# A change to a kernel

A Trainium2 kernel in raw Bass. Each change is traced through the code before it is run; then its result is given, and at the end why.

## The inputs

The reference program's inputs, by name, type and shape:

~~~text
x: float32 [4, 1024, 1024]
fside_BxSxS_0: float32 [4, 1024, 1024]
cond_512: float32 [4, 256]
L0_cond_w: float32 [1024]
L0_cond_u: float32 [1024]
L0_ffn_workspace: float32 [16, 1024]
L0_ffn_compete_w: float32 [16, 1024]
L0_ffn_compete_b: float32 [16]
L0_ffn_write_w: float32 [1024, 1024]
L0_ffn_write_b: float32 [1024]
L0_ffn_in_proj_w: float32 [3072, 1024]
L0_ffn_in_proj_b: float32 [3072]
L0_ffn_out_proj_w: float32 [1024, 1024]
L0_ffn_out_proj_b: float32 [1024]
L0_ffn_ig_w: float32 [1, 1024]
L0_ffn_ig_b: float32 [1]
L0_ffn_norm_pre_w: float32 [1024]
L0_ffn_norm_post_w: float32 [1024]
~~~

## The kernel

This version passes the check below. Parts that the changes do not touch are left out, as marked.

~~~python
import concourse.bass as bass
from concourse import mybir
from contextlib import ExitStack
fp32 = mybir.dt.float32
bf16 = mybir.dt.bfloat16
ALU = mybir.AluOpType
ACT = mybir.ActivationFunctionType
AXX = mybir.AxisListType.X
P = 128
B, T, C = 4, 1024, 1024
TD = 256
S, K = 16, 4
H = C // 64
NC = C // P
NT = B * NC
BS = B * S
HS = H * S
HP = H // 2
Q = 4
TQ = T // Q
EXP_CAP = 10686474581524.463
ER_CAP = 2.0 ** 62
BIG = 3.0e38
SCALE = 0.125
def wait(eng, sem, count):
    if not (isinstance(count, int) and count <= 0):
        eng.wait_ge(sem, count)
# ... lines 28 to 34 stand in the diff
        for p in range(2):
            body(j * 2 + p, p)
    for n in range(NT - 2, NT + lag):
        body(n, n % 2)
def build(nc, xT, kT, x, cond, w_cols, u_cols, work_t, cw_cols, npre_cols, cb_col, wr_T, wr_b, wq, wk_T,
          wv_T, bq_cols, bk_cols, bv_cols, wo_T, wo_b, npost, out):
    with ExitStack() as ctx:
        def sb(name, shape, dt=fp32):
            return ctx.enter_context(nc.sbuf_tensor(name, shape, dt))
        def sem(name):
            return ctx.enter_context(nc.semaphore(name))
        x0T_d = nc.dram_tensor("x0T_scratch", [NT, P, T], fp32).ap()
        x1T_d = nc.dram_tensor("x1T_scratch", [NT, P, C], fp32).ap()
        A_d = nc.dram_tensor("A_scratch", [B, HP, P, NC * 32], fp32).ap()
        Bm_d = nc.dram_tensor("B_scratch", [B, 2, P, C], fp32).ap()
        sb_d = nc.dram_tensor("score_bias_scratch", [B, HP, 32], fp32).ap()
        xres = sb("xres", [P, NT, NC, P])
        ident = sb("ident", [P, P])
        cwz = sb("cwz", [P, NC, 32])
        cws = sb("cws", [P, 2, 32])
        sumsq_w = sb("sumsq_w", [P, 32])
        fold = sb("fold", [P, S])
        rows = sb("rows", [P, P])
        ones_row, head0_row = rows[0:1, :], [rows[64:65, :], rows[96:97, :]]
        tiny = sb("tiny", [P, 4])
        decay = sb("decay", [P, B, NC])
        gain = sb("gain", [P, B, NC])
        ucol = sb("ucol", [P, NT])
        wcol = sb("wcol", [P, NT])
        small = sb("small", [P, 32])
        cbcol = sb("cbcol", [BS, 1])
        bqc = sb("bqc", [P, HP])
        bkc = sb("bkc", [P, HP])
        bvc = sb("bvc", [P, HP])
        nprec = sb("nprec", [P, NC])
        top8 = sb("top8", [BS, 24])
        hstat = sb("hstat", [P, 4])
        work = sb("work", [P, 18944])
        def cut(at, n):
            return work[:, at:at + n]
        banks = [ctx.enter_context(nc.psum_tensor(f"bank{i}", [P, 2 * 512], fp32)) for i in range(4)]
        cin = sem("const_in")
# ... lines 77 to 92 stand in the diff
                nc.gpsimd.memset(fold[:], 0.0).then_inc(c_id, 1)
                nc.gpsimd.memset(ones_row, 1.0).then_inc(c_id, 1)
                pool.wait_ge(c_id, 3)
                nc.gpsimd.affine_select(out=ident[:], in_=ident[:], compare_op=ALU.not_equal, fill=1.0, base=0,
                                        pattern=[[-1, P]], channel_multiplier=1).then_inc(c_id, 1)
                for q in range(Q):
                    nc.gpsimd.affine_select(out=fold[:], in_=fold[:], compare_op=ALU.not_equal, fill=1.0,
                                            base=-32 * q, pattern=[[-1, S]], channel_multiplier=1).then_inc(c_id, 1)
                    pool.wait_ge(c_id, 5 + q)
            @block.vector
            def _(dve):
                n = [0]
                def step(ins):
                    n[0] += 1
                    ins.then_inc(c_dve, 1)
                    dve.wait_ge(c_dve, n[0])
                step(nc.vector.memset(tiny[:, 0:1], -1e-8))
                step(nc.vector.memset(tiny[:, 1:2], 1e-8))
                step(nc.vector.memset(tiny[:, 2:4], 1e-6))
                step(nc.vector.memset(cwz[:], 0.0))
                step(nc.vector.memset(sumsq_w[:], 0.0))
                step(nc.vector.memset(sumsq_w[:, S:S + 1], 1.0))
                step(nc.vector.memset(head0_row[0], 0.0))
                step(nc.vector.memset(head0_row[0].rearrange("o (b r) -> o b r", b=B)[:, :, 0:S], 1.0))
                step(nc.vector.memset(top8[:, 8:16], BIG))
                dve.wait_ge(cin, 9 * 16)
                step(nc.vector.tensor_reduce(small[:, 0:4], condb.rearrange("p (b d) -> p b d", b=B), AXX, ALU.add))
                step(nc.vector.tensor_tensor(cwz[:, :, 0:S], cwraw.rearrange("p (c s) -> p c s", c=NC),
                                             nprec[:].rearrange("p (c o) -> p c o", o=1).broadcast_to([P, NC, S]),
                                             ALU.mult))
                dve.wait_ge(c_act, 3)
                step(nc.vector.tensor_scalar(small[:, 8:12], small[:, 4:8], 1.0, None, ALU.add))
                step(nc.vector.reciprocal(small[:, 12:16], small[:, 8:12]))
                step(nc.vector.tensor_scalar(small[:, 16:20], small[:, 12:16], 0.5, 0.5, ALU.mult, ALU.add))
                step(nc.vector.tensor_scalar(small[:, 20:24], small[:, 12:16], 0.2, 0.8, ALU.mult, ALU.add))
                half = small[:, 16:20].rearrange("p (b o) -> p b o", o=1).broadcast_to([P, B, NC])
                g4 = small[:, 20:24].rearrange("p (b o) -> p b o", o=1).broadcast_to([P, B, NC])
                step(nc.vector.tensor_tensor(decay[:], wcol[:].rearrange("p (b c) -> p b c", b=B), half, ALU.mult))
                step(nc.vector.tensor_copy(gain[:], g4))
                step(nc.vector.memset(head0_row[1], 0.0))
                step(nc.vector.memset(head0_row[1].rearrange("o (b r) -> o b r", b=B)[:, :, 0:S], 1.0))
            @block.scalar
            def _(act):
                nc.scalar.preload_act_table_set("natural_log_exp_and_others")
                act.wait_ge(cin, 9 * 16)
                nc.scalar.activation(wcol[:], wcol[:], ACT.Exp).then_inc(c_act, 1)
                act.wait_ge(c_act, 1)
# ... lines 140 to 147 stand in the diff
        eur = cut(6144, T)
        delta = [cut(1024 * i, T) for i in (7, 8)]
        nf = cut(10240, T)
        nb = cut(11264, T)
        den = [cut(1024 * i, T) for i in (12, 13)]
        db = cut(14336, T)
        x0T = cut(15360, T)
        sq = cut(16384, T)
        lgacc = cut(17408, B * TQ).rearrange("p (b t) -> p b t", b=B)
# ... lines 157 to 169 stand in the diff
        df_ok, db_ok, nf_ok, nb_ok = csem("df_ok"), csem("db_ok"), csem("nf_ok"), csem("nb_ok")
        dv_ok, sum1_ok, den_ok = csem("dv_ok"), csem("sum1_ok"), csem("den_ok")
        l1_ok, guard_ok, l2_ok, s_ok, y_ok = csem("l1_ok"), csem("guard_ok"), csem("l2_ok"), csem("s_ok"), csem("y_ok")
        num_ok, x0_ok, sq_ok, cws_ok = csem("num_ok"), csem("x0_ok"), csem("sq_ok"), csem("cws_ok")
        nat_ok, nat_ev, lg_ok, lg_add = csem("nat_ok"), csem("nat_ev"), csem("lg_ok"), csem("lg_add")
        dv_used, lg_zero = csem("dv_used"), csem("lg_zero")
# ... lines 176 to 189 stand in the diff
                        wait(sp, x0_ok, n - 1)
                        sp.dma_start(x0T_d[n - 2, :, :], x0T).then_inc(x0_out, 16)
                over_tiles(sp, body, 2)
                sp.wait_ge(x0_out, 16 * NT)
            @block.scalar
            def _(act):
                act.wait_ge(c_dve, 19)
                def exps(n, p):
                    wait(act, k_in[p], (n // 2 + 1) * 16)
                    wait(act, ek_ok, n)
                    nc.scalar.activation(ekr, kbuf[p], ACT.Exp).then_inc(ek_raw, 1)
                    wait(act, delta_ok, n)
                    nc.scalar.activation(eur, kbuf[p], ACT.Exp, bias=ucol[:, bass.ds(n, 1)]).then_inc(eu_raw, 1)
# ... lines 203 to 213 stand in the diff
                        wait(act, den_ok, n)
                        d = den[1 - p]
                        nc.scalar.activation(d, d, ACT.Relu, bias=tiny[:, 0:1]).then_inc(guard_ok, 1)
                        wait(act, guard_ok, n)
                        nc.scalar.activation(d, d, ACT.Ln, bias=tiny[:, 1:2]).then_inc(l2_ok, 1)
# ... lines 219 to 224 stand in the diff
                        wait(act, s_ok, n)
                        nc.scalar.activation(den[1 - p], den[1 - p], ACT.Exp, scale=-1.0).then_inc(y_ok, 1)
                    if exists(n - 2):
                        wait(act, nat_ok, n - 1)
                        nc.scalar.activation(xres[:, n - 2, :, :].rearrange("p a c -> p (a c)"), ps_nat[:, :],
                                             ACT.Copy).then_inc(nat_ev, 1)
                over_tiles(act, body, 2)
            @block.vector
            def _(dve):
                nc.vector.memset(lgacc, 0.0).then_inc(lg_zero, 1)
# ... lines 235 to 241 stand in the diff
                        nc.vector.tensor_tensor(ekv, ek, kbuf[p], ALU.mult).then_inc(ekv_ok, 1)
                        wait(dve, eu_raw, n + 1)
# ... lines 244 to 255 stand in the diff
                        nc.vector.tensor_tensor_scan(nb[:, ::-1], dec, ekv[:, ::-1], 0.0, ALU.mult, ALU.add)\
                            .then_inc(nb_ok, 1)
                        wait(dve, er_raw, n + 1)
                        nc.vector.tensor_scalar(rbuf[p], rbuf[p], ER_CAP, None, ALU.min).then_inc(er_ok, 1)
                    if exists(n - 2):
                        wait(dve, lg_ok, n - 1)
                        if isinstance(n, int) and n == 2:
                            dve.wait_ge(lg_zero, 1)
# ... lines 264 to 278 stand in the diff
                def body(n, p):
                    if exists(n):
                        wait(pool, delta_ok, n + 1)
                        nc.gpsimd.tensor_tensor(kbuf[p], delta[p], kbuf[p], ALU.mult).then_inc(dv_ok, 1)
                    if exists(n - 1):
                        wait(pool, l1_ok, n)
                        wait(pool, l2_ok, n)
                        nc.gpsimd.tensor_tensor(den[1 - p], den[1 - p], rbuf[1 - p], ALU.add).then_inc(s_ok, 1)
                    if exists(n):
                        wait(pool, df_ok, n + 1)
                        wait(pool, db_ok, n + 1)
                        nc.gpsimd.tensor_tensor(den[p], den[p], db, ALU.add).then_inc(sum1_ok, 1)
                        wait(pool, sum1_ok, n + 1)
                        nc.gpsimd.tensor_tensor(den[p], den[p], delta[p], ALU.add).then_inc(den_ok, 1)
                over_tiles(pool, body, 1)
            @block.tensor
# ... lines 295 to 300 stand in the diff
                        wait(pe, lg_add, n - 2)
                        for k, (w, v) in enumerate(((cws[:, p, :], x0T), (sumsq_w[:], sq))):
                            for q in range(Q):
                                last = nc.tensor.matmul(ps_lg[32 * q:32 * q + 32, 0:TQ], w,
# ... lines 305 to 327 stand in the diff
        lgT, repl, ew = cut(10240, 1032), cut(11272, 1032), cut(12304, T)
        WTz = cut(8192, 1024).rearrange("p (t b s) -> p t b s", t=NC, b=B)
        Xb = cut(9216, C)
        XbT = cut(14336, NC * BS).rearrange("p (c s) -> p c s", c=NC)
        wbb, tsum = cut(14848, CH), cut(15360, CH)
        nat = [cut(14336, CH), cut(14848, CH)]
        kkz = cut(8192, 1024).rearrange("p (h b s) -> p h b s", h=HP, b=B)
        vvz = cut(9216, 1024).rearrange("p (h b s) -> p h b s", h=HP, b=B)
        stageA = [cut(14336 + 512 * i, 512) for i in range(4)]
        stageB = [cut(8192, 1024)[64 * i:64 * i + 64, :] for i in (0, 1)]
        Amat = cut(10240, 4096).rearrange("p (i h x) -> p i h x", i=2, h=HP)
        Bmat = [cut(at, 2048).rearrange("p (i x) -> p i x", i=2) for at in (14336, 0)]
        sbias = sb("sbias", [P, 2, HS])
        bias_in = [sem("score_bias_in_0"), sem("score_bias_in_1")]
        lognat = cut(16384, NC * BS).rearrange("p (t x) -> p t x", t=NC)
        wsT = cut(16384, NC * BS).rearrange("p (c x) -> p c x", c=NC)
        ws, npb = cut(16896, CH), cut(17920, C)
        brows = cut(17408, CH)
        sbrow, obrow = [brows[0:1, :], brows[32:33, :]], [brows[64:65, :], brows[96:97, :]]
        head_sems, tail_sems = {}, {}
        def stage_sem(held, name):
            if name not in held:
                held[name] = sem(name)
            return held[name]
        def load_bias(sp, t, b):
            wait(sp, bias_in[t], 16 * b)
            sp.dma_start(sbias[:, b % 2, :], sb_d[b:b + 1, :, :].rearrange("o h r -> o (h r)").broadcast_to([P, HS]))\
                .then_inc(bias_in[t], 16)
        xTb = [cut(2048 + 1024 * i, 1024).rearrange("p (c t) -> p c t", c=NC) for i in (0, 1)]
        xT_in = [[sem(f"xT_in_{t}_even"), sem(f"xT_in_{t}_odd")] for t in range(2)]
        def load_x(sp, t, b, tc, m, p):
            if t == 0:
                src = x0T_d[b * NC:(b + 1) * NC, :, bass.ds(tc * P, P)].rearrange("c p t -> p c t")
            else:
                src = x1T_d[m, :, :].rearrange("p (c t) -> p c t", c=NC)
            sp.dma_start(xTb[p], src).then_inc(xT_in[t][p], 16)
        def head(t):
            def hsem(name):
                return stage_sem(head_sems, f"head_{name}")
            c_in, st_s = hsem("rows_in"), hsem("bias_out")
            w_in = [hsem(f"weights_in_{i}") for i in range(3)]
            st_a = [hsem(f"A_out_{i}") for i in range(4)]
            st_b = [hsem("B_out_even"), hsem("B_out_odd")]
            if t == 0:
                lgt_ps, nat_rstd, nat_ln, lognat_ok = (
                    hsem(x) for x in ("lgt_ps", "nat_rstd", "nat_ln", "lognat_ok"))
            lgT_ps, lgT_ok, dtop, sel_ok, repl_ok = (hsem(x) for x in ("lgT_ps", "lgT_ok", "top", "sel", "repl"))
            e4_ok, e_ok, mask_ok, w_ok, wt_ps = (hsem(x) for x in ("e4", "e", "mask", "W", "WT_ps"))
            wtz0, wtz_ok, xb_ps, xb_a, xb_d = (hsem(x) for x in ("WTz0", "WTz", "Xb_ps", "Xb_act", "Xb_dve"))
            xbt_ps, xbt_ok, wr_ps, t1_ok, t2_ok = (hsem(x) for x in ("XbT_ps", "XbT", "write_ps", "t1", "t2"))
            ssq_ok, ln_ok, rs_ok, ws_ok, wst_ps = (hsem(x) for x in ("ssq", "ln", "rstd", "ws", "wsT_ps"))
            wsT_ok, kk_ps, kz, kk_ok, vv_ps, vv_ok = (hsem(x) for x in ("wsT", "kk_ps", "kkz0", "kk", "vv_ps", "vv"))
            ss_ps, kn_ok, vn_ok, kt_ps, vt_ps = (hsem(x) for x in ("ssq_ps", "kk_nat", "vv_nat", "kkT_ps", "vvT_ps"))
            prod_ps, ev_a, ev_d, sb_ps, sb_ok = (hsem(x) for x in ("prod_ps", "ev_act", "ev_dve", "sb_ps", "sb"))
            psA, psB, psX, ps3 = banks[0], banks[1], banks[3], banks[2]
            psC, psK = ps3[:, 0:512], ps3[:, 512:1024]
            psW, psT = psB[:, 0:512], psB[:, 512:1024]
            def prod(i):
                return banks[(0, 3)[i % 2] if i < HP else (0, 3, 1, 2)[i % 4]]
            def wait_product(eng, i, copies=3):
                if i >= 0:
                    eng.wait_ge(ev_d if i % 2 else ev_a,
                                2 * (i // 2 + 1) if i < HP else HP + 3 * ((i - HP) // 2) + copies)
            with nc.Block() as block:
                @block.sync
                def _(sp):
                    def piece(slot, w, i):
                        sp.dma_start(ring[slot], w[:, 4 * i:4 * i + 4, :]).then_inc(w_in[slot], 16)
                    piece(0, wr_T, 0)
                    piece(1, wr_T, 1)
                    if t == 0:
                        sp.wait_ge(lgt_ps, 1)
                        for h in range(2):
                            half = slice(CH * h, CH * h + CH)
                            sp.dma_start(obrow[h], wo_b[half].rearrange("(o c) -> o c", o=1)).then_inc(c_in, 16)
                            sp.dma_start(ws[64 * h:64 * h + 64, :], work_t[:, half]).then_inc(c_in, 16)
                        sp.dma_start(npb, npost.rearrange("(o c) -> o c", o=1).broadcast_to([P, C])).then_inc(c_in, 16)
                    for h in range(2):
                        sp.dma_start(wbb[64 * h:64 * h + 64, :], wr_b[CH * h:CH * h + CH]
                                     .rearrange("(o c) -> o c", o=1).broadcast_to([BS, CH])).then_inc(c_in, 16)
# ... lines 408 to 440 left out
                def _(pe):
                    if t == 0:
                        for i in range(2 * B):
                            last = nc.tensor.transpose(psA[:, i * P:(i + 1) * P],
                                                       lgacc[:, i // 2, (i % 2) * P:(i % 2 + 1) * P], ident[:])
                        last.then_inc(lgt_ps, 1)
                        pe.wait_ge(lognat_ok, B)
                    for c in range(NC):
                        last = nc.tensor.transpose(psB[0:BS, c * P:(c + 1) * P], lognat[:, c, :], ident[:])
                    last.then_inc(lgT_ps, 1)
                    pe.wait_ge(w_ok, 1)
                    for c in range(NC):
                        last = nc.tensor.transpose(psC[:, c * BS:(c + 1) * BS], ew[0:BS, c * P:(c + 1) * P],
                                                   ident[0:BS, 0:BS])
                    last.then_inc(wt_ps, 1)
                    pe.wait_ge(wtz_ok, 1)
                    for c in range(NC):
                        for h in range(2):
                            for b in range(B):
                                last = nc.tensor.matmul(
                                    psX[32 * b:32 * b + 32, 512 * h:512 * h + 512], WTz[:, c, b, :],
                                    xres[:, b * NC + 4 * h:b * NC + 4 * h + 4, c, :],
                                    start=(c == 0), stop=(c == NC - 1), skip_group_check=True)
                    last.then_inc(xb_ps, 1)
                    pe.wait_ge(xb_a, 1)
                    pe.wait_ge(xb_d, 1)
                    for c in range(NC):
                        last = nc.tensor.transpose(psA[:, c * P:(c + 1) * P], Xb[:, c * P:(c + 1) * P], ident[:])
                    last.then_inc(xbt_ps, 1)
                    pe.wait_ge(xbt_ok, 1)
                    def project(ps, xT, i, slot, done):
                        for c in range(4 * i, 4 * i + 4):
                            for q in range(Q):
                                last = nc.tensor.matmul(
                                    ps[32 * q:32 * q + 32, :], xT[:, c, 32 * (q % 2):32 * (q % 2) + 32],
                                    ring[slot][:, c % 4, CH * (q // 2):CH * (q // 2) + CH],
                                    start=(c == 0), stop=(c == NC - 1), skip_group_check=True)
                        last.then_inc(done, 1)
                    def unfold(ps, src, done):
                        for j in range(4):
                            last = nc.tensor.transpose(ps[:, j * P:(j + 1) * P], src[:, j * P:(j + 1) * P], ident[:])
                        last.then_inc(done, 1)
# ... lines 483 to 486 left out
                    for h in range(2):
                        for k in range(2):
                            last = nc.tensor.matmul(psT[64 * h:64 * h + 64, 0:1], ident[:, 64 * k:64 * k + 64],
                                                    hstat[:, 0:1], start=(k == 0), stop=(k == 1),
                                                    skip_group_check=True)
                    last.then_inc(ss_ps, 1)
# ... lines 493 to 505 left out
                    for hp in range(HP):
                        r0 = 32 * (hp // 4)
                        last = nc.tensor.matmul(psK[r0:r0 + 1, hp % 4 * P:(hp % 4 + 1) * P], bqc[:, hp:hp + 1],
                                                kkz[:, hp, :, :], start=True, stop=True)
                    last.then_inc(sb_ps, 1)
                    pe.wait_ge(vn_ok, 1)
                    unfold(psW, nat[1], vt_ps)
                    for i in range(2 * HP):
# ... lines 514 to 521 left out
                        if i < HP:
                            for c in range(NC):
                                last = nc.tensor.matmul(ps[:, c * P:(c + 1) * P],
                                                        ring[slot][:, hp % 4, c * P:(c + 1) * P], kkz[:, hp, :, :],
                                                        start=True, stop=True)
                        else:
                            pe.wait_ge(vv_ok, 4)
                            for h in range(2):
                                cols = slice(512 * h, 512 * h + 512)
                                last = nc.tensor.matmul(ps[:, cols], vvz[:, hp, :, :], ring[slot][:, hp % 4, cols],
                                                        start=True, stop=(hp > 0))
                                if hp == 0:
                                    last = nc.tensor.matmul(ps[:, cols], head0_row[h], obrow[h],
                                                            start=False, stop=True)
                        last.then_inc(prod_ps, 1)
# ... lines 537 to 556 left out
                def _(pool):
                    for s in cond_sems if t == 0 else tail_sems.values():
                        pool.sem_clear(s)
                @block.scalar
                def _(act):
                    nc.scalar.preload_act_table_set("natural_log_exp_and_others")
                    if t == 0:
                        act.wait_ge(lgt_ps, 1)
                        ss = psA[:, :].rearrange("p (g q r) -> p g q r", g=2 * B, q=Q)[:, :, :, S]
# ... lines 566 to 570 left out
                    nc.scalar.activation(lgT[0:BS, 0:T], psB[0:BS, :], ACT.Identity, bias=cbcol[:]).then_inc(lgT_ok, 1)
# ... lines 572 to 574 left out
                    nc.scalar.activation(ew[0:BS, :], lgT[0:BS, 0:T], ACT.Exp, bias=top8[:, 20:21]).then_inc(e_ok, 1)
                    act.wait_ge(xb_ps, 1)
                    nc.scalar.activation(Xb[:, 0:512], psX[:, 0:512], ACT.Copy).then_inc(xb_a, 1)
                    act.wait_ge(t2_ok, 1)
                    nc.scalar.activation(nat[0], tsum, ACT.Square, accum_out=hstat[:, 0:1]).then_inc(ssq_ok, 1)
# ... lines 580 to 585 left out
                    nc.scalar.activation(nat[0], psK, ACT.Copy).then_inc(kn_ok, 1)
                    act.wait_ge(vv_ps, 2)
                    nc.scalar.activation(nat[1], psC, ACT.Copy).then_inc(vn_ok, 1)
                    for i in range(0, 16, 2):
                        copy_product(act, lambda o, x: nc.scalar.activation(o, x, ACT.Copy), i)
                @block.vector
                def _(dve):
                    nc.vector.memset(WTz, 0.0).then_inc(wtz0, 1)
                    nc.vector.memset(lgT[0:BS, T:T + 4], BIG).then_inc(wtz0, 1)
                    if t == 0:
                        dve.wait_ge(nat_rstd, 1)
                        for b in range(B):
                            src = psA[:, b * 256:(b + 1) * 256].rearrange("p (h q r) -> p h q r", h=2, q=Q)
                            rst = small[:, b * 8:(b + 1) * 8].rearrange("p (h q o) -> p h q o", h=2, o=1)
                            dst = lognat[:, :, b * S:(b + 1) * S].rearrange("p (q h) s -> p h q s", h=2)
                            nc.vector.tensor_tensor(dst, src[:, :, :, 0:S], rst.broadcast_to([P, 2, Q, S]),
                                                    ALU.mult).then_inc(lognat_ok, 1)
                    dve.wait_ge(lgT_ok, 1)
                    nc.vector.max(top8[:, 0:8], lgT[0:BS, 0:T]).then_inc(dtop, 1)
                    dve.wait_ge(dtop, 1)
                    nc.vector.tensor_copy(top8[:, 8:12], top8[:, 0:4]).then_inc(sel_ok, 1)
                    nc.vector.tensor_scalar(top8[:, 20:21], top8[:, 0:1], -1.0, None, ALU.mult).then_inc(sel_ok, 1)
                    dve.wait_ge(sel_ok, 1)
                    dve.wait_ge(wtz0, 2)
                    nc.vector.match_replace(repl[0:BS, 0:T + 4], top8[:, 8:16], lgT[0:BS, 0:T + 4], -BIG)\
                        .then_inc(repl_ok, 1)
                    dve.wait_ge(repl_ok, 1)
                    nc.vector.tensor_tensor(repl[0:BS, 0:T], repl[0:BS, 0:T], lgT[0:BS, 0:T], ALU.not_equal)\
# ... lines 614 to 618 left out
                    nc.vector.scalar_tensor_tensor(ew[0:BS, :], repl[0:BS, 0:T], top8[:, 22:23], ew[0:BS, :],
                                                   ALU.mult, ALU.mult).then_inc(w_ok, 1)
                    dve.wait_ge(wt_ps, 1)
                    nc.vector.tensor_copy(WTz[:, :, :, 0:S], psC.rearrange("p (t b s) -> p t b s", t=NC, b=B))\
                        .then_inc(wtz_ok, 1)
                    dve.wait_ge(c_in, 16 * (7 if t == 0 else 2))
                    nc.vector.tensor_tensor(wbb, wbb, ws, ALU.add).then_inc(t1_ok, 1)
# ... lines 626 to 628 left out
                    nc.vector.tensor_copy(XbT.rearrange("p c (b s) -> p c b s", b=B),
                                          psA[:, :].rearrange("p (c b r) -> p c b r", c=NC, b=B)[:, :, :, 0:S])\
# ... lines 631 to 634 left out
                    nc.vector.tensor_tensor(tsum, psW, wbb, ALU.add).then_inc(t2_ok, 1)
                    dve.wait_ge(rs_ok, 1)
                    for h in range(2):
                        rows = slice(64 * h, 64 * h + 64)
                        nc.vector.scalar_tensor_tensor(ws[rows, :], tsum[rows, :], hstat[rows, 2:3],
                                                       npb[rows, CH * h:CH * h + CH], ALU.mult, ALU.mult)\
# ... lines 641 to 645 left out
                    for ps, z, bias, have, done in ((psT, kkz, bkc, kt_ps, kk_ok), (psW, vvz, bvc, vt_ps, vv_ok)):
                        dve.wait_ge(have, 1)
                        for h in range(2):
                            for e in range(2):
                                rows = slice(64 * e, 64 * e + 64)
                                nc.vector.tensor_tensor(
                                    z[rows, 4 * h:4 * h + 4, :, S * e:S * e + S],
                                    ps[rows, :].rearrange("p (j g b s) -> p j g b s", j=4, g=2, b=B)[:, :, h, :, :],
                                    bias[rows, 4 * h:4 * h + 4].rearrange("p (h o i) -> p h o i", o=1, i=1)
                                    .broadcast_to([64, 4, B, S]), ALU.add).then_inc(done, 1)
# ... lines 656 to 670 left out
        def tail(t):
# ... lines 672 to 680 left out
            at_ps, at_ev, o_ps, y_ok, ssq_ok, ln_ok, rs_ok, x1_ok = (
# ... lines 682 to 692 left out
            with nc.Block() as block:
                @block.sync
                def _(sp):
                    def store(m, p):
                        if first:
                            wait(sp, x1_ok, m + 1)
                            sp.dma_start(xres[:, bass.ds(m // NC * NC, NC), m % NC, :],
# ... lines 700 to 709 left out
                    def step(b, tc, m, p):
                        if not (isinstance(m, int) and m < 2):
                            wait(sp, sc_ps, m - 1)
                            load_x(sp, t, b, tc, m, p)
                        if exists(m - 4):
                            store(m - 4, p)
                        if exists(m - 2):
# ... lines 717 to 750 left out
                def _(pe):
                    def scores(m, p, part):
# ... lines 753 to 757 left out
                        for c in range(4 * part, 4 * part + 4):
                            last = nc.tensor.matmul(ps_s[p], xTb[p][:, c, :], Amat[:, i, :, c * 32:c * 32 + 32],
                                                    start=(c == 0), stop=(c == NC - 1))
                        if part == 1:
                            last.then_inc(sc_ps, 1)
                    def body(m, p):
                        if exists(m + 1):
                            scores(m + 1, 1 - p, 0)
                        if exists(m):
                            wait(pe, att_ok, m + 1)
                            wait(pe, at_ev, m)
                            for k in range(2):
                                last = nc.tensor.transpose(ps_at[:, k * P:(k + 1) * P], att[:, k * P:(k + 1) * P],
                                                           ident[:])
                            last.then_inc(at_ps, 1)
                        if exists(m + 1):
                            scores(m + 1, 1 - p, 1)
                        if exists(m):
                            i = m // NC % 2
                            wait(pe, at_ev, m + 1)
                            wait(pe, y_ok, m)
                            for k in range(2):
                                for h in range(2):
                                    cols = slice(512 * h, 512 * h + 512)
                                    last = nc.tensor.matmul(ps_o[:, cols], attT[:, k * P:(k + 1) * P],
                                                            Bmat[k][:, i, cols], start=(k == 0), stop=(k == 1),
                                                            skip_group_check=True)
                            last.then_inc(o_ps, 1)
                        if first and exists(m - 2):
                            wait(pe, xt_ev, m - 1)
                            wait(pe, l_ok, m - 2)
                            for c in range(NC):
                                q = c % Q
                                last = nc.tensor.matmul(ps_l[32 * q:32 * q + 32, :], cwz[:, c, :],
                                                        x1T[:, c * P:(c + 1) * P], start=(c < Q), stop=(c >= Q),
                                                        skip_group_check=True)
                            last.then_inc(l_ps, 1)
                        if first and exists(m - 1):
                            wait(pe, x1_ok, m)
                            for c in range(NC):
                                last = nc.tensor.transpose(ps_x[:, c * P:(c + 1) * P],
                                                           x1s[1 - p][:, c * P:(c + 1) * P], ident[:])
                            last.then_inc(xt_ps, 1)
                        if first and exists(m - 2):
# ... lines 802 to 807 left out
                def _(dve):
                    def submax(m, p):
# ... lines 810 to 812 left out
                        nc.vector.tensor_tensor(sc[p], ps_s[p], sbias[:, m // NC % 2, :], ALU.add)\
# ... lines 814 to 817 left out
                        nc.vector.tensor_tensor(s3, s3,
                                                mx[:].rearrange("p (h o) -> p h o", o=1).broadcast_to([P, H, S]),
                                                ALU.subtract).then_inc(sub_ok, 1)
                    def body(m, p):
                        if exists(m):
                            e3 = sc[p].rearrange("p (h s) -> p h s", h=H)
                            wait(dve, e_ok, m + 1)
                            nc.vector.tensor_reduce(den16[:], e3, AXX, ALU.add).then_inc(sum_ok, 1)
# ... lines 826 to 829 left out
                            nc.vector.tensor_tensor(att.rearrange("p (h s) -> p h s", h=H), e3,
                                                    den16[:].rearrange("p (h o) -> p h o", o=1)
                                                    .broadcast_to([P, H, S]), ALU.mult).then_inc(att_ok, 1)
                        if first and exists(m - 3):
# ... lines 834 to 836 left out
                            nc.vector.tensor_scalar(lognat[:, n % NC, bass.ds(n // NC * S, S)], ps_l2,
                                                    stat2[1 - p][:, 2:3],
                                                    None, ALU.mult).then_inc(l_ok, 1)
                        if exists(m - 1):
# ... lines 841 to 843 left out
                            nc.vector.tensor_tensor(y.rearrange("p (c x) -> p c x", c=NC),
                                                    ps_o[:, :].rearrange("p (c x) -> p c x", c=NC),
                                                    xres[:, bass.ds(n // NC * NC, NC), n % NC, :],
                                                    ALU.add).then_inc(y_ok, 1)
                        if exists(m + 1):
                            submax(m + 1, 1 - p)
                        if exists(m - 1):
# ... lines 851 to 855 left out
                            nc.vector.scalar_tensor_tensor(x1s[1 - p], y, stat[:, 2:3], npb, ALU.mult, ALU.mult)\
# ... lines 857 to 860 left out
                def _(act):
# ... lines 862 to 865 left out
                    def body(m, p):
                        if exists(m):
                            wait(act, at_ps, m + 1)
                            wait(act, o_ps, m)
                            nc.scalar.activation(attT, ps_at, ACT.Copy).then_inc(at_ev, 1)
                        if exists(m - 1):
                            wait(act, y_ok, m)
                            nc.scalar.activation(junk, y, ACT.Square, accum_out=stat[:, 0:1]).then_inc(ssq_ok, 1)
# ... lines 874 to 878 left out
                        if exists(m + 1):
                            expo(m + 1, 1 - p)
                        if first and exists(m - 2):
                            wait(act, l_ps, m - 1)
                            nc.scalar.activation(lp, ps_l, ACT.Copy).then_inc(lp_ok, 1)
                        if first and exists(m - 1):
# ... lines 885 to 887 left out
                            nc.scalar.activation(junk, x1s[1 - p], ACT.Square, accum_out=q[:, 0:1])\
# ... lines 889 to 897 left out
                            nc.scalar.activation(x1T, ps_x[:, :], ACT.Copy).then_inc(xt_ev, 1)
# ... lines 899 to 905 left out
                else:
                    @block.gpsimd
                    def _(pool):
                        def body(m, p):
                            wait(pool, x1_ok, m + 1)
                            wait(pool, xo_in[p], (m // 2 + 1) * 16)
                            nc.gpsimd.tensor_tensor(x1s[p], x1s[p], xo[p], ALU.add).then_inc(fin, 1)
                        over_tiles(pool, body, 0)
        stat2 = [sb("stat_even", [P, 4]), sb("stat_odd", [P, 4])]
        for t in range(2):
            head(t)
            if t == 0:
                cond_ctx.close()
            tail(t)
def kernel(**inputs):
# ... lines 921 to 924 left out
    def cols(v, rep=1):
        return np.tile(v.reshape(-1, P).T, (1, rep))
# ... lines 927 to 929 left out
    arrays = {
        "xT": i["x"].transpose(0, 2, 1).reshape(NT, P, T),
        "kT": i["fside_BxSxS_0"].transpose(0, 2, 1).reshape(NT, P, T),
        "x_nat": i["x"].reshape(NT, P, C),
        "cond": i["cond_512"],
        "w_cols": cols(i["L0_cond_w"], B),
        "u_cols": cols(i["L0_cond_u"], B),
        "workspace": np.tile(i["L0_ffn_workspace"], (B, 1)),
        "cw_cols": chunked(i["L0_ffn_compete_w"].T).reshape(P, NC * S),
        "npre_cols": cols(i["L0_ffn_norm_pre_w"]),
        "cb_col": np.tile(i["L0_ffn_compete_b"], B).reshape(BS, 1),
        "wr_T": chunked(i["L0_ffn_write_w"].T),
        "wr_b": i["L0_ffn_write_b"],
        "wq": chunked(ipw[:C]),
        "wk_T": chunked(ipw[C:2 * C].T),
        "wv_T": chunked(ipw[2 * C:].T),
        "bq_cols": cols(ipb[:C]),
        "bk_cols": cols(ipb[C:2 * C]),
        "bv_cols": cols(ipb[2 * C:]),
        "wo_T": chunked(i["L0_ffn_out_proj_w"].T),
# ... lines 950 to 954 left out
    for name, a in arrays.items():
        a = np.ascontiguousarray(a)
        fed[f"in_{name}"] = a
        args.append(nc.dram_tensor(f"in_{name}", a.shape, mybir.dt.from_np(a.dtype), kind="ExternalInput").ap())
    args.append(nc.dram_tensor("out_0", [NT, P, C], fp32, kind="ExternalOutput").ap())
    build(nc, *args)
    r = run_bass_kernel_spmd(nc, [fed], core_ids=[0])
    return r.results[0]["out_0"].reshape(B, T, C)
~~~

## The check

Each version is built for the chip and then run in the instruction-level simulator with its race detector on. The run must end, and the outputs must be finite and agree with the reference within bounds. A version can fail by a data race, a semaphore race, a deadlock, NaN or inf, wrong values, a read of memory that it has not written, or a refusal by the build. The simulator fills memory that was never written with NaN and refuses most reads of bytes that still belong to an earlier tile.

## Change 1, to the kernel above

~~~diff
--- before.py
+++ after.py
@@ -28,7 +28,7 @@
 def exists(n):
     return not isinstance(n, int) or 0 <= n < NT
 def over_tiles(eng, body, lag):
-    fill = 2 * ((lag + 1) // 2) or 2
+    fill = 4
     for n in range(fill):
         body(n, n % 2)
     with eng.Fori(fill // 2, NT // 2 - 1) as j:
@@ -77,16 +77,28 @@
         c_id = sem("const_ident")
         c_dve = sem("const_dve")
         c_act = sem("const_act")
-        condb = cut(0, B * TD)
-        cwraw = cut(1024, NC * S)
+        condb = cut(16384, B * TD)
+        cwraw = cut(15360, NC * S)
+        cond_sems = []
+        cond_ctx = ExitStack()
+        def csem(name):
+            cond_sems.append(cond_ctx.enter_context(nc.semaphore(name)))
+            return cond_sems[-1]
+        k_in = [csem("k_in_even"), csem("k_in_odd")]
+        r_in = [csem("r_in_even"), csem("r_in_odd")]
+        kbuf = [cut(1024 * i, T) for i in (0, 1)]
+        rbuf = [cut(1024 * i, T) for i in (2, 9)]
         with nc.Block() as block:
             @block.sync
             def _(sp):
+                sp.dma_start(kbuf[0], kT[0, :, :]).then_inc(k_in[0], 16)
                 sp.dma_start(condb.rearrange("p (b d) -> p b d", b=B),
                              cond.rearrange("(o b) d -> o b d", o=1).broadcast_to([P, B, TD])).then_inc(cin, 16)
                 for dst, src in ((wcol[:], w_cols), (ucol[:], u_cols), (cwraw, cw_cols), (nprec[:], npre_cols),
                                  (cbcol[:], cb_col), (bqc[:], bq_cols), (bkc[:], bk_cols), (bvc[:], bv_cols)):
                     sp.dma_start(dst, src).then_inc(cin, 16)
+                sp.dma_start(rbuf[0], xT[0, :, :]).then_inc(r_in[0], 16)
+                sp.dma_start(kbuf[1], kT[1, :, :]).then_inc(k_in[1], 16)
             @block.gpsimd
             def _(pool):
                 nc.gpsimd.memset(ident[:], 0.0).then_inc(c_id, 1)
@@ -140,8 +152,6 @@
                 nc.scalar.activation(wcol[:], wcol[:], ACT.Exp, scale=-1.0).then_inc(c_act, 1)
                 act.wait_ge(c_dve, 10)
                 nc.scalar.activation(small[:, 4:8], small[:, 0:4], ACT.Exp, scale=-1.0).then_inc(c_act, 1)
-        kbuf = [cut(1024 * i, T) for i in (0, 1)]
-        rbuf = [cut(1024 * i, T) for i in (2, 9)]
         ekr = cut(3072, T)
         ek = cut(4096, T)
         ekv = cut(5120, T)
@@ -157,13 +167,6 @@
         ps_num = banks[0:2]
         ps_nat = banks[2]
         ps_lg = banks[3]
-        cond_sems = []
-        cond_ctx = ExitStack()
-        def csem(name):
-            cond_sems.append(cond_ctx.enter_context(nc.semaphore(name)))
-            return cond_sems[-1]
-        k_in = [csem("k_in_even"), csem("k_in_odd")]
-        r_in = [csem("r_in_even"), csem("r_in_odd")]
         x0_out = csem("x0_out")
         ek_raw, eu_raw, er_raw = csem("ek_raw"), csem("eu_raw"), csem("er_raw")
         ek_ok, er_ok, ekv_ok, delta_ok = csem("ek_ok"), csem("er_ok"), csem("ekv_ok"), csem("delta_ok")
@@ -176,14 +179,11 @@
         with nc.Block() as block:
             @block.sync
             def _(sp):
-                def load_k(n, p):
-                    wait(sp, dv_used, n - 1)
-                    sp.dma_start(kbuf[p], kT[n, :, :]).then_inc(k_in[p], 16)
-                load_k(0, 0)
                 def body(n, p):
-                    if exists(n + 1):
-                        load_k(n + 1, 1 - p)
-                    if exists(n):
+                    if exists(n + 1) and not (isinstance(n, int) and n == 0):
+                        wait(sp, dv_used, n)
+                        sp.dma_start(kbuf[1 - p], kT[n + 1, :, :]).then_inc(k_in[1 - p], 16)
+                    if exists(n) and not (isinstance(n, int) and n == 0):
                         wait(sp, s_ok, n - 1)
                         sp.dma_start(rbuf[p], xT[n, :, :]).then_inc(r_in[p], 16)
                     if exists(n - 2):
@@ -203,11 +203,6 @@
                 nc.scalar.preload_act_table_set("natural_log_exp_and_others")
                 exps(0, 0)
                 def body(n, p):
-                    if exists(n - 2):
-                        wait(act, x0_ok, n - 1)
-                        wait(act, lg_ok, n - 2)
-                        nc.scalar.activation(sq, x0T, ACT.Square).then_inc(sq_ok, 1)
-                        nc.scalar.activation(cws[:, p, :], cwz[:, (n - 2) % NC, :], ACT.Copy).then_inc(cws_ok, 1)
                     if exists(n - 1):
                         wait(act, er_ok, n)
                         nc.scalar.activation(rbuf[1 - p], rbuf[1 - p], ACT.Ln, bias=1.0).then_inc(l1_ok, 1)
@@ -219,6 +214,11 @@
                     if exists(n):
                         wait(act, r_in[p], (n // 2 + 1) * 16)
                         nc.scalar.activation(rbuf[p], rbuf[p], ACT.Exp, scale=-1.0).then_inc(er_raw, 1)
+                    if exists(n - 2):
+                        wait(act, x0_ok, n - 1)
+                        wait(act, lg_ok, n - 2)
+                        nc.scalar.activation(sq, x0T, ACT.Square).then_inc(sq_ok, 1)
+                        nc.scalar.activation(cws[:, p, :], cwz[:, (n - 2) % NC, :], ACT.Copy).then_inc(cws_ok, 1)
                     if exists(n + 1):
                         exps(n + 1, 1 - p)
                     if exists(n - 1):
@@ -235,7 +235,7 @@
                 def body(n, p):
                     if exists(n):
                         wait(dve, ek_raw, n + 1)
-                        wait(dve, db_ok, n)
+                        wait(dve, df_ok, n)
                         nc.vector.tensor_scalar(ek, ekr, EXP_CAP, None, ALU.min).then_inc(ek_ok, 1)
                         wait(dve, ek_ok, n + 1)
                         wait(dve, nb_ok, n)
@@ -244,12 +244,22 @@
                         wait(dve, den_ok, n - 1)
                         nc.vector.scalar_tensor_tensor(delta[p], eur, EXP_CAP, ek, ALU.min, ALU.subtract)\
                             .then_inc(delta_ok, 1)
+                    if exists(n - 2):
+                        wait(dve, y_ok, n - 1)
+                        wait(dve, num_ok, n - 1)
+                        wait(dve, x0_out, (n - 2) * 16)
+                        wait(dve, lg_ok, n - 2)
+                        wait(dve, nat_ok, n - 2)
+                        g = gain[:].rearrange("p b c -> p (b c)")[:, bass.ds(n - 2, 1)]
+                        nc.vector.scalar_tensor_tensor(x0T, ps_num[p][:, :], g, den[p], ALU.mult, ALU.mult)\
+                            .then_inc(x0_ok, 1)
+                    if exists(n):
                         dec = decay[:].rearrange("p b c -> p (b c)")[:, bass.ds(n, 1)].broadcast_to([P, T])
-                        wait(dve, x0_ok, n - 1)
-                        nc.vector.tensor_tensor_scan(den[p], dec, ek, 0.0, ALU.mult, ALU.add).then_inc(df_ok, 1)
                         wait(dve, sum1_ok, n)
                         nc.vector.tensor_tensor_scan(db[:, ::-1], dec, ek[:, ::-1], 0.0, ALU.mult, ALU.add)\
                             .then_inc(db_ok, 1)
+                        wait(dve, x0_ok, n - 1)
+                        nc.vector.tensor_tensor_scan(den[p], dec, ek, 0.0, ALU.mult, ALU.add).then_inc(df_ok, 1)
                         wait(dve, ekv_ok, n + 1)
                         wait(dve, num_ok, n)
                         nc.vector.tensor_tensor_scan(nf, dec, ekv, 0.0, ALU.mult, ALU.add).then_inc(nf_ok, 1)
@@ -264,15 +274,6 @@
                         wait(dve, lg_add, n - 2)
                         acc = lgacc[:, (n - 2) // NC, :]
                         nc.vector.tensor_tensor(acc, ps_lg[:, 0:TQ], acc, ALU.add).then_inc(lg_add, 1)
-                    if exists(n - 1):
-                        wait(dve, y_ok, n)
-                        wait(dve, num_ok, n)
-                        wait(dve, x0_out, (n - 1) * 16)
-                        wait(dve, lg_ok, n - 1)
-                        wait(dve, nat_ok, n - 1)
-                        g = gain[:].rearrange("p b c -> p (b c)")[:, bass.ds(n - 1, 1)]
-                        nc.vector.scalar_tensor_tensor(x0T, ps_num[1 - p][:, :], g, den[1 - p], ALU.mult, ALU.mult)\
-                            .then_inc(x0_ok, 1)
                 over_tiles(dve, body, 2)
             @block.gpsimd
             def _(pool):
@@ -295,6 +296,23 @@
             def _(pe):
                 pe.wait_ge(c_id, 8)
                 def body(n, p):
+                    def numerator(v, have, used, k):
+                        wait(pe, have, n + 1)
+                        for h in range(2):
+                            cols = slice(512 * h, 512 * h + 512)
+                            last = nc.tensor.matmul(ps_num[p][:, cols], ident[:], v[:, cols], start=(k == 0),
+                                                    stop=(k == 2), skip_group_check=True)
+                        if used:
+                            last.then_inc(used, 1)
+                    if exists(n - 2):
+                        wait(pe, x0_ok, n - 1)
+                        wait(pe, nat_ev, n - 2)
+                        for tc in range(NC):
+                            last = nc.tensor.transpose(ps_nat[:, tc * P:(tc + 1) * P], x0T[:, tc * P:(tc + 1) * P],
+                                                       ident[:])
+                        last.then_inc(nat_ok, 1)
+                    if exists(n):
+                        numerator(kbuf[p], dv_ok, dv_used, 0)
                     if exists(n - 2):
                         wait(pe, sq_ok, n - 1)
                         wait(pe, cws_ok, n - 1)
@@ -305,23 +323,8 @@
                                                         v[:, q * TQ:(q + 1) * TQ], start=(k == 0), stop=(k == 1))
                         last.then_inc(lg_ok, 1)
                     if exists(n):
-                        wait(pe, x0_ok, n - 1)
-                        for k, (v, have, used) in enumerate(((kbuf[p], dv_ok, dv_used), (nf, nf_ok, None),
-                                                             (nb, nb_ok, num_ok))):
-                            wait(pe, have, n + 1)
-                            for h in range(2):
-                                cols = slice(512 * h, 512 * h + 512)
-                                last = nc.tensor.matmul(ps_num[p][:, cols], ident[:], v[:, cols], start=(k == 0),
-                                                        stop=(k == 2), skip_group_check=True)
-                            if used:
-                                last.then_inc(used, 1)
-                    if exists(n - 1):
-                        wait(pe, x0_ok, n)
-                        wait(pe, nat_ev, n - 1)
-                        for tc in range(NC):
-                            last = nc.tensor.transpose(ps_nat[:, tc * P:(tc + 1) * P], x0T[:, tc * P:(tc + 1) * P],
-                                                       ident[:])
-                        last.then_inc(nat_ok, 1)
+                        numerator(nf, nf_ok, None, 1)
+                        numerator(nb, nb_ok, num_ok, 2)
                 over_tiles(pe, body, 2)
         CH = C // 2
         ring = [cut(at, 4096).rearrange("p (a c) -> p a c", a=4) for at in (0, 4096, 10240)]
~~~

### Trace

1. Hunks in order.
- `over_tiles`: `fill` becomes 4 for every caller, tail stage included.
- First block: `condb` moves to column 16384 and `cwraw` to 15360. `cond_sems`, `k_in`, `r_in`, `kbuf` and `rbuf` are created earlier. Three prefetch DMAs are added on sync.
- The old definitions are deleted (two hunks).
- Sync, main block: `load_k(0,0)` goes away, and body 0 skips both loads.
- ACT: the `sq`/`cws` pair moves below the `er_raw` Exp.
- DVE: the `ek` guard becomes `df_ok`; x0 of tile n-2 now runs in body n before the scans; `db` is scanned before `df`; the old x0 of n-1 is deleted.
- PE: the `numerator` helper is added. The order is transposes of n-2, numerator k=0, logits of n-2, numerator k=1, 2.

2. Loop coverage. NT = 32. The prologue runs n = 0..3, `Fori(2, 15)` gives j = 2..14 and n = 4..29, and the tail is n = 30..31+lag. Each n occurs once. Symbolic n starts at 4, so `exists(n - k)` taken as true is right for k up to 4. Printed tail-stage bodies reach back m-4 (`store(m - 4, p)`), m-3 and m-2, and at m = 4 the smallest tile is 0. At n = 29, n+1 = 30 is in range. Some tail lines and the lags passed there are left out; the printed ones fit.

3. Do the prefetches hit memory in use? `kbuf[0]` is 0..1023, `kbuf[1]` 1024..2047, `rbuf[0]` 2048..3071. `cwraw` takes 128 columns, 15360..15487; `condb` takes 16384..17407. All are disjoint. The `condb` end equals the `lgacc` start 17408, and the memset of `lgacc` is in the next block anyway. `x0T` and `sq` overlay the constants only in the second block, after DVE steps 10 and 11 have been waited for on `c_dve`.

4. Does `cin` still mean nine constants? The condb DMA plus eight in the loop make 9, and waits are at `9 * 16`. The prefetches use `k_in` and `r_in`, so no foreign increment enters `cin`. `exps(0, 0)` waits `k_in[0]` at 16, `exps(1, 1)` waits `k_in[1]` at 16, and body 0 of ACT waits `r_in[0]` at 16. In flight across the block end they are still covered by a full count of 16, which the Trainium skill's DMA page says means that all data landed.

5. Later loads. Body 1 of sync waits `dv_used` 1 and loads tile 2 into `kbuf[0]`, then loads tile 1 into `rbuf[1]` with no prior user. Body 2 waits `dv_used` 2, loads tile 3 into `kbuf[1]`, waits `s_ok` 1 and loads tile 2 into `rbuf[0]`. Each `k_in[p]` thus has one DMA in flight: `dv_used` n follows PE of tile n-1, which follows Pool's `dv_ok`, which follows `delta_ok` and thus the Exp reads. The total is 16 loads per slot, prefetch included, agreeing with `(n // 2 + 1) * 16`. `dv_used` is incremented once per tile, on the last k=0 matmul.

6. DVE, `ek` guard. `ek` of tile n-1 is read by the db scan and then the df scan. `wait(dve, df_ok, n)` covers the last reader. Could db still be reading? The Trainium skill's tensor page calls DVE strict FIFO, and df comes behind db; Pool's `sum1_ok` also waits for both. The delta read is earlier still. Closed by df being the later of the two.

7. DVE, x0 in body n. It reads `ps_num[p]` and `den[p]` of tile n-2, same parity. `y_ok` n-1 is reached with tile n-2's final Exp (ACT body n-1), and `num_ok` n-1 with PE's k=2 of tile n-2. The target `x0T` held tile n-3: the DMA read is closed by `x0_out` (n-2)*16, logits by `lg_ok` n-2, transposes by `nat_ok` n-2, and ACT's Square through PE's `sq_ok` wait before `lg_ok`. For n = 2 the counts are y_ok 1, num_ok 1, and zeros, which are skipped. For n = 33 they are 32, 32, 31*16, 31, 31, all produced.

8. `den[p]` is rewritten by the df scan of tile n. It waits `x0_ok` n-1, that is tile n-2's x0, issued just above. Pool adds to `den[p]` only after `df_ok` n+1 and `db_ok` n+1. `db` is rewritten after `sum1_ok` n, so Pool has read tile n-1. `nf` waits `num_ok` n, which also frees `nb`. All are closed.

9. PE, `ps_num[p]` with k=0 of tile n: does it overwrite tile n-2 before x0 reads it? The explicit wait left the numerator, but the transposes just before execute `wait(pe, x0_ok, n - 1)` whenever n-2 exists. For n = 0, 1 there is no earlier tile. That closes both write-after-read and a bank collision, since tile n-1 lies in the other two-bank tensor.

10. The accumulation group is now interrupted by logits. Could their `start=True` clear the numerator's bits? The Trainium skill's PSUM page limits that clearing to the written bank and quadrants. Logits write `banks[3]`, transposes `banks[2]`, the numerator `banks[0]` or `[1]`. The sums survive, and k=1, 2 add. `ps_lg` is reused after `lg_add` n-2, and `ps_nat` after `nat_ev` n-2.

11. ACT, moved `sq`. It waits `x0_ok` n-1 and `lg_ok` n-2, so the old `sq` has been consumed, and `cws[:, p]` as well. `sq_ok` and `cws_ok` counts are unchanged.

12. Cycle test in a middle trip, n = 10. DVE x0 of tile 8 needs `y_ok` 9 from ACT body 9, `num_ok` 9 from PE body 8, `x0_out` 128 from sync body 9, and `lg_ok` 8 and `nat_ok` 8 from PE body 9. Does PE body 9 depend on DVE body 10? Its transposes need `x0_ok` 8 (DVE body 9) and `nat_ev` 7 (ACT body 8); k=0 needs `dv_ok` 10, from Pool body 9 after `delta_ok` 10 (DVE body 9); logits need `sq_ok` 8 (ACT body 9) and `lg_add` 7 (DVE body 8). No.

13. ACT body 9 needs `er_ok` 9 and `den_ok` 9 from bodies 8, `r_in` for tile 9 (sync after `s_ok` 8, Pool body 8), `x0_ok` 8, `lg_ok` 7, then exps(10) with `ek_ok` 10 and `delta_ok` 10. Its y needs `s_ok` 9 from Pool body 9, which needs `l1_ok` 9 and `l2_ok` 9, earlier in ACT body 9. Its last copy needs `nat_ok` 8, first in PE body 9. No dependence on DVE body 10.

14. Inside DVE body 10 the late waits are `sum1_ok` 10 (Pool body 9), `num_ok` 10 (end of PE body 9), `er_raw` 11 and `lg_ok` 9. `er_raw` 11 is ACT body 10 before its x0 wait, needing `den_ok` 10. `lg_ok` 9 is PE body 10: x0 of tile 8 is done, `dv_ok` 11 follows `delta_ok` 11 issued earlier, and `sq_ok` 9 follows x0. PE's k=1 needs `nf_ok` 11, already issued, and its k=2 needs `nb_ok` 11, likewise. No cycle.

15. Ends. DVE, ACT, PE and sync run to n = 33 with lag 2, so x0, logits, transposes, copy and store of tile 31 all occur. Pool's lag 1 covers `s_ok` 32. Sync's closing `16 * NT` on `x0_out` matches 32 stores. With n = 2 now a Python integer, the `lg_zero` wait is emitted and is met by the memset. The semaphores moved earlier still join `cond_sems`, cleared in head(0) after the main block.

16. Weighing. No fault is found. The riskiest new access is PE's k=0 numerator write into `ps_num[p]` without its own wait; it is closed by `wait(pe, x0_ok, n - 1)` in the transpose branch right before it. The remaining doubt is the unprinted tail-stage code under `fill = 4` and the DMAs in flight over the block end. The forecast is a pass.

Verdict before the run: it passes the check (chance of passing: 88 in 100).

### Result

The version passed the check.

## Why change 1 passed

A near version failed with a data race:

~~~text
RaceCondition: Single-core race (core 0)
WRITE(work) without proper synchronization with prior op READ(work) which is DVE instruction #25, but this WRITE is only synchronized with DVE instructions through #24.
Prior Instruction I-487 : DVE TensorScalarPtr out=[dt.float32@work_set+12288:[[18944, 128], [1, 1024]]] in=[dt.float32@decay_set:[[32, 128], [0, 1024]], 0, dt.float32@work_set+4096:[[18944, 128], [1, 1024]]] op0=AluOpType.mult reverse0=False op1=AluOpType.add reverse1=False apply_transpose=False is_tensor_scalar_addr=False is_scalar_tensor_tensor=True is_tensor_tensor_scan=True negate_second_output=False  update:S[df_ok]++1
[cut]
~~~

From that version to this one:

~~~diff
--- before.py
+++ after.py
@@ -236,5 +236,5 @@
                     if exists(n):
                         wait(dve, ek_raw, n + 1)
-                        wait(dve, db_ok, n)
+                        wait(dve, df_ok, n)
                         nc.vector.tensor_scalar(ek, ekr, EXP_CAP, None, ALU.min).then_inc(ek_ok, 1)
                         wait(dve, ek_ok, n + 1)
~~~

The most fragile place is the reuse of `ek`. Change 1 issues the `db` scan first and the `df` scan second, and both read `ek`. The next body overwrites it with `nc.vector.tensor_scalar(ek, ekr, EXP_CAP, None, ALU.min)`, so the wait before that write must cover the later reader. `wait(dve, df_ok, n)` does.

The near version kept `wait(dve, db_ok, n)`, which was right while `db` was the last scan of `ek`. Its message shows the gap. The prior instruction, I-487, is a scan that reads `work` at 4096, the start of `ek`, writes 12288, the start of `den[0]`, and updates `df_ok`. The overwrite was synchronised only through DVE instruction #24, while the scan is #25. The racing write itself is cut from the message. It is likely the next tile's `ek` write, since the only differing line is the wait just before it.

The deciding rule is in the message: the write must be synchronised with the prior read, even on one engine. The vector-engine page supports it by saying that the DRAIN does not make a same-engine read-after-write safe, though it measures that hazard and not this write-after-read. The wait on `df_ok` also covers the earlier `db` scan, because ScalarE, VectorE and GpSimdE queues are strict FIFO and the checker counts DVE instructions "through #24".

On a chip. No chip run of this version is shown, and a pass in the simulator leaves that open.

The trace in hindsight. The forecast was right. Step 6 decided it: it asked who last reads `ek` and closed the question with `wait(dve, df_ok, n)`. 

Step 6 adds a prop that carries nothing: Pool's `sum1_ok` does follow both scans, but DVE waits for `sum1_ok` of that tile only after the new `ek` is written. The `df_ok` wait alone orders the overwrite. Step 16 ranked PE's k=0 write as riskiest. That access is closed by `wait(pe, x0_ok, n - 1)`, yet the near version's run shows the `ek` guard was the tighter spot.

The pass settles step 16's doubts, in the simulator, about `fill = 4` with the unprinted tail code and about prefetches in flight across the block end. Step 2 rested partly on those left-out lines.

To carry over. When two same-engine readers of a buffer are swapped, check that the wait guarding the next overwrite covers the reader that now comes last. A wait on the earlier one leaves the later read unordered.
